# A change to a kernel

A Trainium2 kernel in raw Bass. Each change is traced through the code before it is run; then its result is given, and at the end why.

## The inputs

From the reference program:

~~~python
kernel_name = 'mk_flamingo_gated_d1_seqx_r4_68bb3c'
~~~

The reference program's inputs, by name, type and shape:

~~~text
x: float32 [16, 112, 512]
ctx_512: float32 [16, 375, 128]
g_xattn: float32 [1]
g_ffn: float32 [1]
L0_xattn_Wq: float32 [2048, 512]
L0_xattn_w_kc_q: float32 [16, 128, 384]
L0_xattn_w_kc_kv: float32 [16, 128, 128]
L0_xattn_W_qr: float32 [16, 384, 64]
L0_xattn_W_kr: float32 [16, 128, 64]
L0_xattn_Wo: float32 [512, 2048]
L0_ffn_gate_w: float32 [64, 512]
L0_ffn_gu_w: float32 [64, 256, 512]
L0_ffn_dp_w: float32 [64, 512, 128]
L0_ffn_sh_gate_w: float32 [128, 512]
L0_ffn_sh_up_w: float32 [128, 512]
L0_ffn_sh_down_w: float32 [512, 128]
L0_ffn_sh_gate1_w: float32 [1, 512]
~~~

## The kernel

This version passes the check below. Parts that the changes do not touch are left out, as marked.

~~~python
from contextlib import ExitStack
import numpy as np
import concourse.bass as bass
from concourse import mybir
F32 = mybir.dt.float32
F32R = mybir.dt.float32r
I32 = mybir.dt.int32
U32 = mybir.dt.uint32
ALU = mybir.AluOpType
ACT = mybir.ActivationFunctionType
AX_X = mybir.AxisListType.X
B, S, C = 16, 112, 512
L, D = 375, 128
H, K, Q, R = 16, 128, 384, 64
E, I, TOP = 64, 128, 8
EPS = 1e-5
P = 128
CJ = C // P
QC = 3
# ... lines 20 to 23 left out
GB = 4
NG = B // GB
GT = GB * S
ROWS = H * S
RT = ROWS // P
# ... lines 29 to 73 left out
NBK = -(-RT // 4)
TB = 4
TURN_LAG, ATTEND_LAG = 4, 2
ROPE_STEPS = ("cos", "sin left", "sin right", "add", "high", "low")
# ... lines 78 to 83 stand in the diff
START = {2: (0, 12, 20, 28), 1: (0, 9, 18, 28)}
SCATTERS = {"scatter low": range(TOP // 2), "scatter high": range(TOP // 2, TOP),
            **{f"scatter {k}": range(k, k + 1) for k in range(TOP)}}
NR = 16
R_TOP, R_LEFT, R_MASK, R_CHOSEN, R_SHIFT, R_EACH, R_RANKED, R_POS, R_COUNT = 1, 3, 4, 5, 6, 7, 12, 15, 16
# ... lines 89 to 93 left out
NF, NO, NX, NW, NV, NP = 3, 4, 8, 2, 4, 4
V_LATE_WEIGHTS, V_LATE_TOKENS = range(NV, NV + 6), range(NV + 6, NV + 9)
V_LATE = range(NV, NV + 9)
LAST_RING = [h for h in range(H) if h not in V_LATE]
# ... lines 98 to 103 left out
def left_over(g):
    return [*range((g + 1) * GB - LEFT[g], (g + 1) * GB)]
def slots(g, i):
    at = START[LEFT[g]][i]
    whole = {"turn": at + 2, "router": at + 4, "choose": at + 5, "rank": at + 7, "place": at + 8}
    if g:
        whole.update({f"scatter {k}": at + 9 + k for k in range(TOP)})
    return {"stats": max(0, at - 2), "norm": max(1, at - 1), **(whole if i < GB - LEFT[g] else {})}
def between(g, slot):
    if g == 0:
        return []
    if g == 2 and slot in BEHIND_FILL_AT:
        n = BEHIND_FILL_AT.index(slot)
# ... lines 117 to 120 left out
def held(p):
    if p == NG:
        return [B - 3, B - 2]
    return left_over(p - 1) if p else []
# ... lines 125 to 131 stand in the diff
LATE = {HALF + 1: ("norm", FIRST_LATE), HALF + 2: ("turn", FIRST_LATE), HALF + 3: ("norm", FIRST_LATE + 1),
        HALF + 4: ("router", FIRST_LATE), HALF + 5: ("choose", FIRST_LATE), HALF + 6: ("norm", FIRST_LATE + 2),
        HALF + 7: ("rank", FIRST_LATE), HALF + 8: ("place", FIRST_LATE), HALF + 9: ("scatter low", FIRST_LATE),
        HALF + 11: ("scatter high", FIRST_LATE)}
LAST = B - 1
END = [(step, LAST) for step in ("keep", "stats", "norm", "turn", "router", "choose", "rank", "place", "order",
# ... lines 138 to 140 left out
def rope_done(m):
    return ROPES * (m // QC) + (2, 4, 7)[m % QC]
def scaled_by(n):
    g, t = n // (GB * RT), n % (GB * RT) + 2
    if g == NG - 1 and HALF <= t:
        if n % 2 and t - HALF in POOL_FREE:
# ... lines 147 to 150 left out
for _n in range(B * RT):
    SCALED[_n] = scaled_by(_n), sum(scaled_by(m) == scaled_by(_n) for m in range(_n + 1))
def route_banks(b):
    if b == LAST:
# ... lines 155 to 163 stand in the diff
    return min(TB * blk + TB - 1, RT - 1)
def attend_at(t):
    i = t - TURN_LAG - ATTEND_LAG
# ... lines 167 to 169 left out
    return (b, tile // TB) if tile % TB == TB - 1 or tile == RT - 1 else None
# ... lines 171 to 177 left out
def rows_put(x):
    return sum(TILES[y][1] for y in range(x % NY, x + 1, NY))
def build(nc, a, out):
    with ExitStack() as ctx:
        def kept(name, shape, dt=F32):
            return ctx.enter_context(nc.sbuf_tensor(name, shape, dt))
        def sem(name):
            return ctx.enter_context(nc.semaphore(name))
        bank = [ctx.enter_context(nc.psum_tensor(f"bank{i}", [P, 512], F32)) for i in range(8)]
# ... lines 187 to 199 left out
        before = kept("before", [S, S])
# ... lines 201 to 220 left out
        tanh_g = kept("tanh_g", [P, 2])
# ... lines 222 to 228 left out
        def sb(name, shape, dt=F32):
            return att_ctx.enter_context(nc.sbuf_tensor(name, shape, dt))
        with ExitStack() as late_ctx:
            v_late = [[late_ctx.enter_context(nc.sbuf_tensor(f"v_late{h}{p}", [D, C], F32R)) for p in "hl"]
# ... lines 233 to 242 left out
        v_w = [[sb(f"v_w{i}{p}", [D, C], F32R) for p in "hl"] for i in range(2)]
# ... lines 244 to 246 left out
        with ExitStack() as late_ctx:
            v_late += [[late_ctx.enter_context(nc.sbuf_tensor(f"v_late{h}{p}", [D, C], F32R)) for p in "hl"]
# ... lines 249 to 256 left out
        row_max = sb("row_max", [P, NP])
# ... lines 258 to 273 left out
        with ExitStack() as turn_ctx:
            def turn_sb(name, shape, dt=F32):
                return turn_ctx.enter_context(nc.sbuf_tensor(name, shape, dt))
# ... lines 277 to 280 left out
        prob = [sb(f"prob{i}", [P, L]) for i in range(NP)]
        prob_t = [[sb(f"prob_t{i}{p}", [LP, LJ, TB * P], F32R) for p in "hl"] for i in range(2)]
        q_t = [sb(f"q_t{p}", [D, GB, H, S], F32R) for p in "hl"]
        def q_rows(part, b, at, width):
            return q_t[part][:, b % GB, :, :].rearrange("d h s -> d (h s)")[:, at:at + width]
        att_ctx.close()
        with ExitStack() as expert_ctx:
            def expert_sb(name, shape, dt=F32):
                return expert_ctx.enter_context(nc.sbuf_tensor(name, shape, dt))
# ... lines 290 to 331 left out
        s_v_late = sem("s_v_late")
# ... lines 333 to 338 left out
        s_vl = [sem(f"s_vl{i}") for i in range(NV)]
# ... lines 340 to 345 left out
        s_ql, s_rope, s_radd = sem("s_ql"), sem("s_rope"), sem("s_radd")
        s_qd, s_qd_hi, s_qd_lo = sem("s_qd"), sem("s_qd_hi"), sem("s_qd_lo")
        s_krope, s_kt, s_kt_hi, s_kt_lo = sem("s_krope"), sem("s_kt"), sem("s_kt_hi"), sem("s_kt_lo")
        s_score, s_max, s_exp, s_inv = sem("s_score"), sem("s_max"), sem("s_exp"), sem("s_inv")
        s_scaled = {who: sem(f"s_scaled_{who}") for who in ("act", "pool", "dve")}
# ... lines 351 to 356 stand in the diff
        s_base_st = [sem(f"s_base_st{i}") for i in range(2)]
        s_slots = [sem(f"s_slots{i}") for i in range(NROWS + 2)]
        s_blank = sem("s_blank")
# ... lines 360 to 370 left out
        lp = {n: sem(f"s_loop_{n}") for n in ("load", "found", "own", "next", "to", "rows", "turn", "turned",
                                              "gu", "tanh", "half", "inner", "down", "y", "stored")}
        s_loop_put = sem("s_loop_put_dma")
        s_sh_tr, s_sh_out, s_sh_tanh, s_sh_wt, s_sh_v, s_sh_w = s_qp, s_qd, s_hk_hi, s_qd_hi, s_hk_lo, s_qd_lo
        s_p_pair, s_p_add, s_p_sum, s_base_in = s_radd, s_xlow, s_x2, s_zero
        s_p_out, p_out_from = s_x[:NC], 16 * B // NX
        def wait_attention_over(eng):
            eng.wait_ge(s_route, NR * B)
# ... lines 379 to 397 left out
        def sync(sp):
# ... lines 399 to 434 left out
            def reload_wcq(n):
                if H <= n < NQ:
                    sp.wait_ge(s_ql, QC * (n - 1))
# ... lines 438 to 464 left out
            def store_v(h):
                sp.wait_ge(s_v_lo, h + 1)
                for p in range(2):
                    sp.dma_start(v_dram[h, p], v_w[h % 2][p][:].bitcast(F32)).then_inc(s_v_st[h % 2], 16)
            def load_v(n):
                if n < NG * H + len(LAST_RING):
                    h = n % H if n < NG * H else LAST_RING[n - NG * H]
                    if n >= NV:
                        sp.wait_ge(s_o, n - NV + 1)
# ... lines 474 to 477 left out
                    for p in range(2):
                        sp.dma_start(v_w[n % NV][p][:].bitcast(F32), v_dram[h, p]).then_inc(s_vl[n % NV], 16)
            def load_v_late():
# ... lines 481 to 485 left out
                for h in V_LATE:
                    for p in range(2):
                        sp.dma_start(v_late[h - V_LATE[0]][p][:].bitcast(F32), v_dram[h, p]).then_inc(s_v_late, 16)
# ... lines 489 to 495 left out
            def load_early():
                sp.wait_ge(s_o, NG * H)
# ... lines 498 to 504 left out
            def finish(step, b):
                if step == "norm":
                    sp.wait_ge(s_nm2, b + 1)
                    i = row_buffer(b)
                    sp.dma_start(xn2_dram[b * S:(b + 1) * S, :], rows[i][:, 0:C]).then_inc(s_xn2_st[i], 16)
                    sp.dma_start(base[b * S:(b + 1) * S, :], x_sb[b % NX][:]).then_inc(s_base_st[b // GB % 2], 16)
# ... lines 511 to 638 left out
            def load_parts(i):
                if i >= NC:
                    sp.wait_ge(s_p_pair, QC * NQ + i - NC + 1)
# ... lines 642 to 652 left out
        def tensor(pe):
            def products(out_ap, weights, moving, first, last):
                (wh, wl), (mh, ml) = weights, moving
                pe.matmul(out_ap, wh, mh, start=first, stop=False)
                pe.matmul(out_ap, wh, ml, start=False, stop=False)
                return pe.matmul(out_ap, wl, mh, start=False, stop=last)
            def turn_x(b):
                pe.wait_ge(s_nm1, b + 1)
                if b >= GB:
# ... lines 662 to 664 left out
                    if b % GB == 0 and b > GB:
                        pe.wait_ge(s_route, NR * (b - GB - LEFT[b // GB - 2]))
# ... lines 667 to 670 left out
            def turn_context(b):
# ... lines 672 to 678 left out
                elif b == B - GB + 1:
                    pe.wait_ge(s_route, NR * (B - GB - LEFT[NG - 2]))
# ... lines 681 to 685 left out
            def project(g, h):
# ... lines 687 to 691 left out
                    pe.wait_ge(s_wq_lo, n + 1)
                if h:
                    pe.wait_ge(s_hk_lo, n)
# ... lines 695 to 703 stand in the diff
                m.then_inc(s_qp, 1)
            def latent(g, h):
                n = g * H + h
# ... lines 707 to 709 left out
                    pe.wait_ge(s_wcq_hi, n + 1)
                    pe.wait_ge(s_wcq_lo, n + 1)
                pe.wait_ge(s_hk_lo, n + 1)
# ... lines 713 to 718 stand in the diff
                        pe.wait_ge(s_rope, rope_done(m - 4))
                    products(bank[1 + m % 4][0:QW, 0:GT], [w[:, c * QW:(c + 1) * QW] for w in wcq_s[n % 2]],
                             [x[:] for x in q_hk[h % 2]], True, True).then_inc(s_ql, 1)
            def fold_m(h):
# ... lines 723 to 725 left out
                for c in range(QC):
# ... lines 727 to 736 left out
            def to_context(g, h):
# ... lines 738 to 742 left out
                if h:
                    pe.wait_ge(s_qd_lo, n)
                for c in range(QC):
                    pe.wait_ge(s_radd, QC * n + c + 1)
                    m = pe.matmul(bank[5][:, 0:GT], m_w[n % NW][:, c, :], q_rope[h % 2][:, c, :],
                                  start=(c == 0), stop=(c == QC - 1))
                m.then_inc(s_qd, 1)
            def score_tile(g, b, t):
# ... lines 751 to 761 stand in the diff
                bk = 3 + n % 2
                who, value = SCALED[n]
                pe.wait_ge(s_scaled[who], value)
                if n >= 2:
                    pe.wait_ge(s_pt_lo, n - 1)
                if n == (B - GB) * RT + HALF - TURN_LAG:
                    pe.wait_ge(s_x2, B - GB + 1)
                    pe.wait_ge(s_x2t, B - GB)
                for j in range(LJ):
                    m = pe.transpose(bank[bk][0:LP, j * P:(j + 1) * P], prob[n % NP][:, j * LP:(j + 1) * LP], ident[:])
                m.then_inc(s_pt, 1)
            def attend(g, b, blk):
                n, width = b * NBK + blk, min(TB, RT - TB * blk) * P
                bk = 5 + n % 2
                pe.wait_ge(s_pt_lo, b * RT + block_end(blk) + 1)
                if blk == 0:
# ... lines 778 to 783 stand in the diff
                    pe.wait_ge(s_x2, B - 1)
                for j in range(LJ):
# ... lines 786 to 820 stand in the diff
                        pe.wait_ge(s_kt_lo, B)
                        pe.wait_ge(s_route, NR * b)
                    elif b in left_over(b // GB) or b > B - GB:
                        pe.wait_ge(s_x2t, b)
                    elif b < B - GB:
                        pe.wait_ge(s_route, NR * (b - 1) + R_RANKED)
                    for j in range(CJ):
                        m = pe.transpose(bank[turned][:, j * S:(j + 1) * S], rows[row_buffer(b)][:, j * P:(j + 1) * P],
                                         ident[0:S, 0:S])
                    m.then_inc(s_x2tr, 1)
                if step == "router":
                    pe.wait_ge(s_x2t, b + 1)
                    if 0 < b < B - GB and b not in left_over(b // GB):
                        pe.wait_ge(s_route, NR * (b - 1) + R_MASK)
                    if b in left_over(NG - 2):
                        pe.wait_ge(s_kt_lo, B)
                    for j in range(CJ):
                        m = pe.matmul(bank[logits][0:S, 0:E], xn2_t[:, j, :], token_w[:, j, 0:E],
# ... lines 839 to 844 stand in the diff
                if step == "order":
                    pe.wait_ge(s_route, NR * b + R_COUNT)
                    pe.matmul(bank[6][0:E, 0:P], count[:], ones[:], start=True, stop=True)
                    pe.matmul(bank[6][0:E, P:P + E], ones[:, 0:E], count[:], start=True, stop=True).then_inc(s_total, 1)
                    pe.wait_ge(s_ranked, 5)
                    pe.matmul(bank[7][:, 0:E], number[:], at_place[:], start=True, stop=True)
                    pe.matmul(bank[7][:, E:2 * E], total[:], at_place[:], start=True, stop=True).then_inc(s_total, 1)
# ... lines 852 to 854 left out
            for g in range(NG):
                for h in range(H + 2):
# ... lines 857 to 860 left out
                    if 1 <= h <= H:
                        latent(g, h - 1)
                    if g == 0 and h == CONTEXT_AT:
# ... lines 864 to 869 stand in the diff
                        fold_v(h - FOLD_AT)
                    for step, b in between(g, 2 * h + 1):
                        finish(step, b)
# ... lines 873 to 882 stand in the diff
                        turn_tile(g * GB + (t - TURN_LAG) // RT, (t - TURN_LAG) % RT)
# ... lines 884 to 896 stand in the diff
                size, tiles = TILES[x]
                pe.wait_ge(s_xg[x % NXE], 16 * (x // NXE + 1))
                for t in range(tiles):
# ... lines 900 to 933 left out
            def body(eng, r, x):
# ... lines 935 to 937 left out
                m.then_inc(lp["turn"], 1)
# ... lines 939 to 983 left out
        def vector(dve):
# ... lines 985 to 1003 left out
            def turn_context(b):
                high, low = kv_t[b % 2]
                dve.wait_ge(s_kt_hi, b + 1)
                dve.tensor_tensor(low[:, 0:L], bank[7][:, 0:L], high[:, 0:L], ALU.subtract).then_inc(s_kt_lo, 1)
# ... lines 1008 to 1019 left out
            def latent(n):
                rope, half = q_rope[n % 2], QW // 2
                for c in range(QC):
# ... lines 1023 to 1029 left out
                    if n >= 1:
                        dve.wait_ge(s_radd, QC * (n - 1) + other + 1)
                    src = bank[1 + m % 4][:, 0:GT].rearrange("p (b s) -> p b s", b=GB)
                    dve.tensor_tensor(rope[:, c, :].rearrange("p (b s) -> p b s", b=GB), src,
                                      cos_q[:, c, :].unsqueeze(1).to_broadcast([QW, GB, S]), ALU.mult).then_inc(s_rope, 1)
                    for at, to, size in ((0, 0, QW),) if c < 2 else ((0, half, half), (half, 0, half)):
                        table = sin_q[at:at + size, other, :].unsqueeze(1).to_broadcast([size, GB, S])
                        dve.tensor_tensor(q_sin[to:to + size, other, :].rearrange("p (b s) -> p b s", b=GB),
                                          src[at:at + size], table, ALU.mult).then_inc(s_rope, 1)
            def to_context(n):
                h = n % H
                dve.wait_ge(s_qd_hi, n + 1)
                dve.tensor_tensor(q_t[1][:, :, h, :], bank[5][:, 0:GT].rearrange("p (b s) -> p b s", b=GB),
                                  q_t[0][:, :, h, :], ALU.subtract).then_inc(s_qd_lo, 1)
            def score_tile(n):
                i = n % NP
# ... lines 1046 to 1052 stand in the diff
                if n >= NP:
                    who, value = SCALED[n - NP]
                    dve.wait_ge(s_scaled[who], value)
                dve.reciprocal(row_inv[:, i:i + 1], row_sum[:, i:i + 1]).then_inc(s_inv, 1)
            def normalise(n):
                i = n % NP
                if SCALED[n][0] == "dve":
                    dve.wait_ge(s_inv, n + 1)
                    dve.tensor_scalar(prob[i][:], prob[i][:], row_inv[:, i:i + 1], None, ALU.mult)\
                       .then_inc(s_scaled["dve"], 1)
            def split_low(b, t):
                n = b * RT + t
                high, low = (p[:, :, (t % TB) * P:(t % TB + 1) * P] for p in prob_t[(b * NBK + t // TB) % 2])
                dve.wait_ge(s_pt_hi, n + 1)
                dve.tensor_tensor(low, bank[3 + n % 2][0:LP, 0:LJ * P].rearrange("p (j r) -> p j r", j=LJ), high,
                                  ALU.subtract).then_inc(s_pt_lo, 1)
            def keep_context(b, blk):
                n, width = b * NBK + blk, min(TB, RT - TB * blk) * P
                dve.wait_ge(s_ctx_hi, n + 1)
                dve.tensor_tensor(q_rows(1, b, blk * TB * P, width), bank[5 + n % 2][:, 0:width],
                                  q_rows(0, b, blk * TB * P, width), ALU.subtract).then_inc(s_ctx_lo, 1)
            def stats_x2(b):
                st = ln_stats[b % GB]
                dve.wait_ge(s_x2, b + 1)
                if b >= GB:
                    dve.wait_ge(s_nm2, b - GB + 1)
                dve.bn_stats(st[:, 0:6], x_sb[b % NX][:]).then_inc(s_bn2, 1)
# ... lines 1080 to 1086 stand in the diff
                    if p == NG - 1:
# ... lines 1088 to 1096 stand in the diff
                row = rows[row_buffer(b)]
                dve.wait_ge(s_token, b + 1)
                if b:
                    dve.wait_ge(s_route, at)
                dve.max(top[:], lg).then_inc(s_route, 1)
                dve.wait_ge(s_route, at + R_TOP)
                dve.max_index(top_i[:], top[:], lg).then_inc(s_route, 1)
                dve.match_replace(out=left[:], in_to_replace=top[:], in_values=lg, imm_value=-3.4028235e38)\
                   .then_inc(s_route, 1)
                dve.wait_ge(s_route, at + R_LEFT)
                dve.tensor_tensor(mask[:], left[:], lg, ALU.not_equal).then_inc(s_route, 1)
                dve.tensor_copy(row[:, ID_AT:W_AT].rearrange("s (a k) -> s a k", a=2),
                                top_i[:].unsqueeze(1).to_broadcast([S, 2, TOP])).then_inc(s_route, 1)
                dve.tensor_scalar(small[:, 0:1], top[:, 0:1], -1.0, None, ALU.mult).then_inc(s_route, 1)
                dve.wait_ge(s_route, at + R_CHOSEN)
                each = [S, TOP, E]
                dve.tensor_tensor(scratch_e[:], expert[:].unsqueeze(1).to_broadcast(each),
                                  row[:, ID_AT:ID_AT + TOP].unsqueeze(2).to_broadcast(each), ALU.is_equal).then_inc(s_route, 1)
                dve.wait_ge(s_weigh, b + 1)
                dve.reciprocal(small[:, 2:3], small[:, 1:2]).then_inc(s_route, 1)
                dve.wait_ge(s_route, at + R_EACH + 1)
                dve.tensor_tensor(small[:, 3:4], small[:, 2:3], tanh_g[0:S, 1:2], ALU.mult).then_inc(s_route, 1)
                dve.wait_ge(s_route, at + R_EACH + 2)
                dve.tensor_scalar(row[:, W_AT:TO_AT], raised[:], small[:, 3:4], None, ALU.mult).then_inc(s_route, 1)
                dve.tensor_scalar(row[:, TO_AT:RW], own_row[:], float(b * S * KY), None, ALU.add).then_inc(s_route, 1)
            def put_in_place(b):
                at, ranks = NR * b, bank[route_banks(b)[2]][0:S, 0:E]
                dve.wait_ge(s_rank, b + 1)
                dve.tensor_tensor(rank_sb[:], ranks, expert_entries[:], ALU.add).then_inc(s_route, 1)
                dve.wait_ge(s_route, at + R_RANKED)
                dve.tensor_tensor(scratch_e[:], scratch_e[:], rank_sb[:].unsqueeze(1).to_broadcast([S, TOP, E]), ALU.mult)\
                   .then_inc(s_route, 1)
                dve.wait_ge(s_route, at + R_RANKED + 1)
                dve.tensor_reduce(place[:], scratch_e[:], AX_X, ALU.add).then_inc(s_route, 1)
                dve.wait_ge(s_route, at + R_RANKED + 2)
                dve.tensor_copy(pos_i[row_buffer(b)][:], place[:]).then_inc(s_route, 1)
                dve.tensor_tensor(count[:], count[:], mask[:], ALU.add).then_inc(s_route, 1)
            def finish(step, b):
                if step == "keep":
                    keep_x2(b)
                if step == "stats":
                    stats_x2(b)
                if step == "norm":
                    st = ln_stats[b % GB]
                    i, earlier = row_buffer(b), row_before(b)
                    if earlier is not None:
                        dve.wait_ge(s_x2tr, earlier + 1)
                        dve.wait_ge(s_xn2_st[i], 16 * row_uses(earlier))
                        dve.wait_ge(s_slots[i], 16 * TOP * row_uses(earlier))
                    dve.wait_ge(s_rs2, 2 * (b + 1))
                    dve.tensor_scalar(rows[i][:, 0:C], x_sb[b % NX][:], st[:, 6:7], st[:, 0:1], ALU.subtract, ALU.mult)\
                       .then_inc(s_nm2, 1)
                if step == "choose":
                    choose(b)
                if step == "place":
                    put_in_place(b)
                if step == "order":
                    dve.wait_ge(s_total, 1)
                    dve.tensor_copy(total[:], bank[6][0:E, 0:P]).then_inc(s_ranked, 1)
                    dve.tensor_tensor(key_own[:], bank[6][0:E, 0:1], lower_own[:], ALU.add).then_inc(s_ranked, 1)
                    dve.tensor_tensor(key[:], bank[6][0:E, P:P + E], lower_first[:], ALU.add).then_inc(s_ranked, 1)
                    dve.wait_ge(s_ranked, 3)
                    dve.tensor_scalar(left[0:E, :], key[:], key_own[:], 0.0, ALU.is_gt, ALU.add, accum_out=place_of[:])\
                       .then_inc(s_ranked, 1)
                    dve.wait_ge(s_ranked, 4)
                    dve.tensor_scalar(at_place[:], expert[0:E, :], place_of[:], None, ALU.is_equal).then_inc(s_ranked, 1)
                    dve.wait_ge(s_total, 2)
                    dve.tensor_copy(order[:], bank[7][0:1, 0:E]).then_inc(s_order, 1)
                    dve.tensor_copy(order_f[:], bank[7][:, 0:E]).then_inc(s_order, 1)
            dve.wait_ge(s_first, 32)
            for part in (*kv_t[0], *kv_t[1]):
                dve.tensor_scalar(part[:, L:L + 1], ident[:, 0:1], 0.0, None, ALU.mult).then_inc(s_pad, 1)
# ... lines 1169 to 1177 left out
            for g in range(NG):
                for h in range(H + 2):
# ... lines 1180 to 1185 left out
                    if 1 <= h <= H:
                        latent(g * H + h - 1)
                    if g == 0 and h == CONTEXT_AT:
# ... lines 1189 to 1194 stand in the diff
                        finish(step, b)
                if g == 0:
                    fold_v(H - 1)
                    dve.wait_ge(s_late, LATE_LOADED)
                for t in range(GB * RT + ALL_LAGS):
# ... lines 1200 to 1206 stand in the diff
                            choose(b)
                            put_in_place(b)
                        project_out(NG - 1)
                    if g == NG - 1 and LATE.get(t):
                        finish(*LATE.get(t))
                    if attend_at(t - 1):
                        b, blk = attend_at(t - 1)
                        keep_context(g * GB + b, blk)
                    if 0 <= t - 2 < GB * RT:
                        normalise(n - 2)
                    if 0 <= t - TURN_LAG < GB * RT:
                        split_low(g * GB + (t - TURN_LAG) // RT, (t - TURN_LAG) % RT)
# ... lines 1219 to 1237 left out
            dve.tensor_scalar(excess[:], excess[:], (TR - 1) / 2, 1.0 / TR, ALU.add, ALU.mult).then_inc(s_rounds, 1)
            dve.wait_ge(s_rounds, 2)
            dve.tensor_reduce(most[:, 0:1], excess[:], AX_X, ALU.max).then_inc(s_rounds, 1)
            dve.wait_ge(s_rounds, 3)
            dve.tensor_scalar(most[:, 1:2], most[:, 0:1], ROUND, -ROUND, ALU.add, ALU.add).then_inc(s_rounds, 1)
# ... lines 1243 to 1246 left out
            def turn(x):
# ... lines 1248 to 1261 left out
            def inner(x):
# ... lines 1263 to 1270 left out
                dve.scalar_tensor_tensor(both, half, 0.5, bank[4][:, 0:cap], ALU.mult, ALU.mult).then_inc(s_inner, 1)
# ... lines 1272 to 1277 left out
            def find_own(x):
# ... lines 1279 to 1287 left out
                dve.scalar_tensor_tensor(found[0:size, 0:n, :], row[:, :, ID_AT:W_AT], order_f[0:size, x:x + 1],
                                         row[:, :, W_AT:RW], ALU.is_equal, ALU.mult).then_inc(s_own, 1)
# ... lines 1290 to 1300 left out
            dve.tensor_scalar(l_room, bank[7][0:1, E:2 * E], float(-TR), 0.0, ALU.add, ALU.max).then_inc(s_rounds, 1)
            dve.tensor_scalar(l_first, bank[7][0:1, 0:E], float(SPAN), None, ALU.mult).then_inc(s_rounds, 1)
# ... lines 1303 to 1305 left out
            dve.tensor_tensor(starts[:], l_at, l_first, ALU.add).then_inc(s_rounds, 1)
# ... lines 1307 to 1313 left out
            def body(eng, r, x):
                row, at_x = x_g[0][0:TR, 0, :], bass.ds(x, 1)
                take(eng, "load", 32)
                eng.scalar_tensor_tensor(found[0:TR, 0, :], row[:, ID_AT:W_AT], order_f[0:TR, at_x], row[:, W_AT:RW],
                                         ALU.is_equal, ALU.mult).then_inc(lp["found"], 1)
# ... lines 1319 to 1322 left out
                eng.tensor_tensor(l_to[:], l_own[:, 1:2], spare[0:TR, 3 * NY:], ALU.max).then_inc(lp["to"], 1)
# ... lines 1324 to 1326 left out
                eng.tensor_tensor(starts[:, at_x], l_at[:, at_x], l_first[:, at_x], ALU.add).then_inc(lp["to"], 1)
                take(eng, "to", 2)
                eng.nop().then_inc(lp["rows"], 1)
                take(eng, "tanh")
                eng.scalar_tensor_tensor(e_half[0][:, 0:TR], e_tanh[0][:, 0:TR], 1.0, bank[2][:, 0:TR], ALU.add,
                                         ALU.mult).then_inc(lp["half"], 1)
                take(eng, "half")
                eng.scalar_tensor_tensor(e_inner[0][:, 0:TR], e_half[0][:, 0:TR], 0.5, bank[3][:, 0:TR], ALU.mult,
                                         ALU.mult).then_inc(lp["inner"], 1)
            behind_loop(dve, body)
            def shared_product(i):
# ... lines 1338 to 1342 left out
                dve.scalar_tensor_tensor(sh_v[i % 2][:], sh_t[i % 2][:], 1.0, gate, ALU.add, ALU.mult).then_inc(s_sh_v, 1)
# ... lines 1344 to 1348 left out
            def add_six(i):
                k = p_in[i % NC]
                dve.wait_ge(s_p_in[i % NC], 16 * (i // NC + 1))
                dve.tensor_tensor(k[:, 0:4, :], k[:, 0:4, :], k[:, 4:8, :], ALU.add).then_inc(s_p_add, 1)
                dve.wait_ge(s_p_add, B + 2 * i + 1)
                dve.tensor_tensor(k[:, 0:2, :], k[:, 0:2, :], k[:, 2:4, :], ALU.add).then_inc(s_p_add, 1)
            def add_base(i):
                o = p_sum[i % NC]
                dve.wait_ge(s_p_pair, QC * NQ + i + 1)
                dve.wait_ge(s_sh_out, NQ + i + 1)
                dve.tensor_tensor(o[:], o[:], bank[5 + i % 3][:], ALU.add).then_inc(s_p_sum, 1)
            AHEAD = 2
            dve.tensor_scalar(tanh_quarter[:], tanh_g[:, 1:2], 0.25, None, ALU.mult).then_inc(s_pad, 1)
# ... lines 1362 to 1369 left out
        def scalar(act):
# ... lines 1371 to 1376 left out
            def high_context(b):
                act.wait_ge(s_krope, 6 * b + 4)
                if b >= 2:
                    act.wait_ge(s_ctx, NBK * (b - 1))
                act.activation(kv_r[b % 2][0][:], kv_full[:], ACT.Copy).then_inc(s_krope, 1)
            def turn_context(b):
# ... lines 1383 to 1385 left out
                act.activation(kv_t[b % 2][0][:, 0:L], bank[7][:, 0:L], ACT.Copy).then_inc(s_kt_hi, 1)
# ... lines 1387 to 1393 left out
            def split_wcq(n):
                if n < H:
                    act.wait_ge(s_wcq_ld[n % NW], 16 * (n // NW + 1))
                    if n >= 2:
                        act.wait_ge(s_ql, QC * (n - 1))
                        act.wait_ge(s_wcq_st[n % 2], 32 * (n // 2))
                    act.activation(wcq_s[n % 2][0][:], wcq[n % NW][:], ACT.Copy).then_inc(s_wcq_hi, 1)
            def project(n):
                act.wait_ge(s_qp, n + 1)
                if n >= 2:
                    act.wait_ge(s_ql, QC * (n - 1))
                act.activation(q_hk[n % 2][0][:], bank[0][:, 0:GT], ACT.Copy).then_inc(s_hk_hi, 1)
            def to_context(n):
                g, h = divmod(n, H)
                act.wait_ge(s_qd, n + 1)
                if h == 0 and g:
                    act.wait_ge(s_o, g * H)
                act.activation(q_t[0][:, :, h, :], bank[5][:, 0:GT].rearrange("p (b s) -> p b s", b=GB), ACT.Copy)\
                   .then_inc(s_qd_hi, 1)
            def fold_m(h):
# ... lines 1414 to 1417 left out
                act.activation(m_w[h % NW][:], bank[6][0:QW, 0:QC * D].rearrange("p (c d) -> p c d", d=D), ACT.Copy)\
                   .then_inc(s_m_copy, 1)
            def exponentials(n):
                i = n % NP
                act.wait_ge(s_max, n + 1)
# ... lines 1423 to 1429 stand in the diff
                if SCALED[n][0] == "act":
                    act.wait_ge(s_inv, n + 1)
                    act.activation(prob[i][:], prob[i][:], ACT.Copy, scale=row_inv[:, i:i + 1])\
                       .then_inc(s_scaled["act"], 1)
            def split_high(b, t):
                n, blk = b * RT + t, b * NBK + t // TB
                act.wait_ge(s_pt, n + 1)
                if blk >= 2:
                    act.wait_ge(s_ctx, blk - 1)
                act.activation(prob_t[blk % 2][0][:, :, (t % TB) * P:(t % TB + 1) * P],
                               bank[3 + n % 2][0:LP, 0:LJ * P].rearrange("p (j r) -> p j r", j=LJ), ACT.Copy)\
                   .then_inc(s_pt_hi, 1)
            def keep_context(b, blk):
                n, width = b * NBK + blk, min(TB, RT - TB * blk) * P
                act.wait_ge(s_ctx, n + 1)
                act.activation(q_rows(0, b, blk * TB * P, width), bank[5 + n % 2][:, 0:width], ACT.Copy)\
                   .then_inc(s_ctx_hi, 1)
            def fold_v(h):
# ... lines 1448 to 1450 left out
                act.activation(v_w[h % 2][0][:], bank[7][:], ACT.Copy).then_inc(s_v_hi, 1)
            def finish(step, b):
                if step == "turn":
                    act.wait_ge(s_x2tr, b + 1)
                    if b:
                        act.wait_ge(s_token, b)
                    act.activation(xn2_t[:], bank[route_banks(b)[0]][:, 0:CJ * S].rearrange("p (j s) -> p j s", j=CJ),
                                   ACT.Copy).then_inc(s_x2t, 1)
                if step == "choose":
                    act.wait_ge(s_route, NR * b + R_SHIFT)
                    act.activation(raised[:], top[:], ACT.Exp, bias=small[:, 0:1], accum_out=small[:, 1:2])\
                       .then_inc(s_weigh, 1)
# ... lines 1463 to 1465 left out
            for g in range(NG):
                for h in range(H + 2):
# ... lines 1468 to 1473 left out
                    if g == 0 and h == CONTEXT_AT - 1:
                        high_context(0)
                    if g == 0 and h == CONTEXT_AT:
# ... lines 1477 to 1482 stand in the diff
                        fold_v(h - FOLD_AT)
                    for step, b in between(g, 2 * h + 1):
                        finish(step, b)
                if g == 0:
                    act.wait_ge(s_late, LATE_LOADED)
                    act.activation(tanh_g[:], gates[:], ACT.Tanh).then_inc(s_tanh, 1)
                for t in range(GB * RT + ALL_LAGS):
                    n = g * GB * RT + t
                    if g == NG - 1 and t == HALF:
                        for b in held(NG - 1):
                            finish("turn", b)
                            finish("choose", b)
                    if g == NG - 1 and LATE.get(t):
                        finish(*LATE.get(t))
                    if attend_at(t - 1):
                        b, blk = attend_at(t - 1)
# ... lines 1499 to 1505 stand in the diff
                    if t < GB * RT:
                        b, i = g * GB + t // RT, t % RT
                        if i == 7 and b + GB < B:
                            turn_x(b + GB)
                        if ROPE_AT.get(i) == "high" and b + 1 < B:
# ... lines 1511 to 1513 left out
                for b in held(g if g < NG - 1 else NG):
                    finish("turn", b)
                    finish("choose", b)
            for step, b in END:
                finish(step, b)
            act.wait_ge(s_route, NR * B)
            def turn(x):
# ... lines 1521 to 1596 left out
        def gpsimd(pool):
            def spread(st, s_bn, s_rs, b):
                pool.wait_ge(s_bn, 2 * (b + 1))
                pool.tensor_scalar(st[:, 0:1], st[:, 7:8], EPS, None, ALU.add).then_inc(s_rs, 1)
# ... lines 1601 to 1607 left out
            def rope_context(b, step):
                hd = D // 2
                if step == "cos":
# ... lines 1611 to 1616 left out
                    pool.tensor_tensor(kv_full[:], kv_raw[:], cos_k[:], ALU.mult).then_inc(s_krope, 1)
                if step == "sin left":
                    pool.tensor_tensor(kv_tmp[:, :, 0:hd], kv_raw[:, :, hd:D], sin_k[:, :, 0:hd], ALU.mult).then_inc(s_krope, 1)
                if step == "sin right":
                    pool.tensor_tensor(kv_tmp[:, :, hd:D], kv_raw[:, :, 0:hd], sin_k[:, :, hd:D], ALU.mult).then_inc(s_krope, 1)
                if step == "add":
                    pool.wait_ge(s_krope, 6 * b + 3)
                    pool.tensor_tensor(kv_full[:], kv_full[:], kv_tmp[:], ALU.add).then_inc(s_krope, 1)
# ... lines 1625 to 1628 left out
            def latent(n):
                o = q_rope[n % 2]
                for c in range(QC):
                    pool.wait_ge(s_rope, ROPES * n + (4, 4, 7)[c])
                    pool.tensor_tensor(o[:, c, :], o[:, c, :], q_sin[:, c, :], ALU.add).then_inc(s_radd, 1)
# ... lines 1634 to 1639 left out
            def project_out(p):
                if p == NG - 1:
                    for b in PASSES[p]:
                        spread(ln_stats[b % GB], s_bn2, s_rs2, b)
            def finish(step, b):
                if step == "stats":
                    spread(ln_stats[b % GB], s_bn2, s_rs2, b)
                for k in SCATTERS.get(step, ()):
                    i = row_buffer(b)
                    if k % (TOP // 2) == 0:
                        pool.wait_ge(s_route, NR * b + R_POS)
                        pool.wait_ge(s_zero, 16 * E)
                    pool.indirect_dma_start(slot_rows, bass.IndirectOffsetOnAxis(ap=pos_i[i][:, k:k + 1], axis=0),
                                            rows[i][:], None).then_inc(s_slots[i], 16)
# ... lines 1654 to 1712 left out
            def body(eng, r, x):
# ... lines 1714 to 1717 left out
                eng.nop().then_inc(lp["stored"], 1)
            behind_loop(pool, body)
            for i in range(CT):
# ... lines 1721 to 1724 left out
                pool.tensor_tensor(p_sum[i % NC][:], k[:, 0, :], k[:, 1, :], ALU.add).then_inc(s_p_pair, 1)
# ... lines 1726 to 1764 left out
~~~

## The check

Each version is built for the chip and then run in the instruction-level simulator with its race detector on. The run must end, and the outputs must be finite and agree with the reference within bounds. A version can fail by a data race, a semaphore race, a deadlock, NaN or inf, wrong values, a read of memory that it has not written, or a refusal by the build. The simulator fills memory that was never written with NaN and refuses most reads of bytes that still belong to an earlier tile. The race detector takes semaphore waits and drains, with what follows from them, as order. Queue order serves between TensorE's matmuls and transposes, except in the row-tile case below; on another engine it does not order a compute instruction's write after an earlier compute instruction's read, whatever the distance. It also counts as data races, when nothing orders them, two engines on one PSUM bank and 32-partition quadrant, reads included; two matmuls from different row tiles of one tiling mode into one bank and quadrant; and two Pool instructions in which different Q7 cores both read or both write the same 16 partitions, the cores being counted from each operand's start partition. A wait on an engine's compute instruction covers its earlier compute instructions. Most reads of SBUF or PSUM bytes last written under another tensor's name are refused, padding included.

## Change 1, to the kernel above

~~~diff
--- before.py
+++ after.py
@@ -78,6 +78,9 @@
 ROPE_AT = {5 + n: step for n, step in enumerate(ROPE_STEPS)}
 ALL_LAGS = TURN_LAG + ATTEND_LAG + 1
 HALF = (GB - 1) * RT + ALL_LAGS
+EARLY_SCORES = 3
+OUT_BANK = (7, 0, 1, 2)
+EARLY_HEADS = ({1: (0,), 3: (1,)}, {1: (0, 1), 3: (2, 3)})
 PASSES = [tuple(range(g * GB, (g + 1) * GB)) for g in range(NG - 1)] + [(B - 4, B - 3, B - 2), (B - 1,)]
 STORE_LAG = 4
 LEFT = (2, 2, 1, 0)
@@ -125,7 +128,7 @@
 def beside(p, h):
     at = {NG - 1: ({"turn": 0, "router": 2, "rank": 6},),
           NG: ({"turn": 0, "router": 1, "rank": 5}, {"turn": 3, "router": 6, "rank": 11})}.get(
-              p, ({"turn": 0, "router": 1, "rank": 3}, {"turn": 2, "router": 4, "rank": 7}))
+              p, ({"turn": 2, "router": 3, "rank": 5}, {"turn": 4, "router": 6, "rank": 9}))
     return [(step, b) for b, heads in zip(held(p), at) for step, head in heads.items() if head == h]
 LATE_LOADED = 16 * 13
 FIRST_LATE = B - GB
@@ -155,9 +158,21 @@
         return 4, 5, 3
     if b in left_over(NG - 2):
         return 3, 7, 7
-    if b in left_over(b // GB) or b in held(NG):
+    if b in held(NG):
         return 0, 1 + b % 2, 3
+    if b in left_over(b // GB):
+        return 3, 5 + b % 2, 4
     return 7, 7 if b >= B - GB else 6, 7
+def out_bank(b):
+    return OUT_BANK[b % GB] if b < B - GB else 4 + b % GB
+def score_bank(n):
+    return n % (GB * RT) % 3
+def blocks_for(h):
+    return ((h + 1) * S - 1) // (TB * P) + 1
+def heads_in(t):
+    return min(H, (t * P + P - 1) // S + 1)
+def early_heads(g, t):
+    return EARLY_HEADS[g == NG - 1].get(t - GB * RT, ())
 def x_bank(b):
     return 4 + b if b < GB else 7
 def block_end(blk):
@@ -351,6 +366,7 @@
         s_pt, s_pt_hi, s_pt_lo = sem("s_pt"), sem("s_pt_hi"), sem("s_pt_lo")
         s_ctx, s_ctx_hi, s_ctx_lo = sem("s_ctx"), sem("s_ctx_hi"), sem("s_ctx_lo")
         s_v_hi, s_v_lo, s_o, s_x2 = sem("s_v_hi"), sem("s_v_lo"), sem("s_o"), sem("s_x2_made")
+        s_out = sem("s_out")
         s_x2tr, s_x2t, s_route = sem("s_x2tr"), sem("s_x2t"), sem("s_route")
         s_token, s_rank, s_weigh = sem("s_token"), sem("s_rank"), sem("s_weigh")
         s_xn2_st = [sem(f"s_xn2_st{i}") for i in range(NROWS + 2)]
@@ -695,9 +711,7 @@
                 else:
                     pe.wait_ge(s_xlow, (g + 1) * GB)
                     if g:
-                        pe.wait_ge(s_exp, g * GB * RT)
-                    if g >= 2:
-                        pe.wait_ge(s_route, NR * (g - 1) * GB)
+                        pe.wait_ge(s_x2, (g - 1) * GB + OUT_BANK.index(0) + 1)
                 for j in range(CJ):
                     m = products(bank[0][:, 0:GT], [w[:, j, :] for w in wq_s[n % 2]],
                                  [x[:, j, :, :].rearrange("p b s -> p (b s)") for x in xn_t], j == 0, j == CJ - 1)
@@ -713,6 +727,8 @@
                 if h == 0 and g:
                     pe.wait_ge(s_pt_lo, g * GB * RT)
                     pe.wait_ge(s_x2, g * GB)
+                    if g >= 2:
+                        pe.wait_ge(s_route, NR * (g - 1) * GB)
                 for c in range(QC):
                     m = QC * n + c
                     if m >= 4:
@@ -751,11 +767,14 @@
                 n = b * RT + t
                 if t == 0:
                     pe.wait_ge(s_kt_lo, b + 1)
-                    if b % GB == 0:
-                        pe.wait_ge(s_qd_lo, (g + 1) * H)
-                if n >= 3:
+                if b % GB == 0:
+                    pe.wait_ge(s_qd_lo, g * H + heads_in(t))
+                if b % GB == 0 and t < EARLY_SCORES:
+                    if t:
+                        pe.wait_ge(s_rope, rope_done(QC * (g + 1) * H - 5 + t))
+                else:
                     pe.wait_ge(s_exp, n - 2)
-                products(bank[n % 3][:, 0:L + 1], [q_rows(p, b, t * P, P) for p in range(2)],
+                products(bank[score_bank(n)][:, 0:L + 1], [q_rows(p, b, t * P, P) for p in range(2)],
                          [k[:] for k in kv_t[b % 2]], True, True).then_inc(s_score, 1)
             def turn_tile(b, t):
                 n = b * RT + t
@@ -778,6 +797,8 @@
                     pe.wait_ge(s_krope, 6 * (b + 1))
                 if n >= 2:
                     pe.wait_ge(s_ctx_lo, n - 1)
+                if b % GB == 0 and blk == 0:
+                    pe.wait_ge(s_qd_lo, (g + 1) * H)
                 if b % GB == 0 and blk == 0 and g:
                     pe.wait_ge(s_route, NR * (g * GB - LEFT[g - 1]))
                 if n == (B - 1) * NBK:
@@ -786,35 +807,46 @@
                     m = products(bank[bk][:, 0:width], [k[:, j, :] for k in kv_r[b % 2]],
                                  [p[:, j, 0:width] for p in prob_t[n % 2]], j == 0, j == LJ - 1)
                 m.then_inc(s_ctx, 1)
-            def project_out(p):
+            def out_head(p, h):
                 batches = PASSES[p]
-                pe.wait_ge(s_ctx_lo, NBK * (batches[-1] + 1))
-                if p < NG - 1:
-                    pe.wait_ge(s_pt_lo, RT * (batches[-1] + 1))
+                if p == NG - 1:
+                    if h == 0:
+                        pe.wait_ge(s_ctx_lo, NBK * (batches[-1] + 1))
+                        pe.wait_ge(s_pt_lo, RT * batches[0] + HALF - TURN_LAG)
+                else:
+                    pe.wait_ge(s_ctx_lo, NBK * batches[-1] + blocks_for(h))
+                if p < NG - 1 and h == 0:
+                    pe.wait_ge(s_exp, RT * (batches[-1] + 1))
                     pe.wait_ge(s_kt_lo, batches[-1] + 2)
                     pe.wait_ge(s_xlow, batches[-1] + GB + 1)
-                elif p == NG - 1:
-                    pe.wait_ge(s_pt_lo, RT * batches[0] + HALF - TURN_LAG)
+                if p == NG and h == 0:
+                    pe.wait_ge(s_exp, RT * B)
+                    pe.wait_ge(s_route, NR * (B - GB + 1))
+                for step, b in beside(p, h):
+                    finish(step, b)
+                if p == NG and h in V_LATE:
+                    pe.wait_ge(s_v_late, 32 * len(V_LATE))
+                    v_h = v_late[h - V_LATE[0]]
                 else:
-                    pe.wait_ge(s_route, NR * (B - GB + 1))
-                for h in range(H):
-                    for step, b in beside(p, h):
-                        finish(step, b)
-                    if p == NG and h in V_LATE:
-                        pe.wait_ge(s_v_late, 32 * len(V_LATE))
-                        v_h = v_late[h - V_LATE[0]]
-                    else:
-                        n = p * H + h if p < NG else p * H + LAST_RING.index(h)
-                        pe.wait_ge(s_vl[n % NV], 32 * (n // NV + 1))
-                        v_h = v_w[n % NV]
-                    for b in batches:
-                        m = products(bank[4 + b % GB][0:S, :], [q[:, b % GB, h, :] for q in q_t],
-                                     [v[:] for v in v_h], h == 0, h == H - 1)
+                    n = p * H + h if p < NG else p * H + LAST_RING.index(h)
+                    pe.wait_ge(s_vl[n % NV], 32 * (n // NV + 1))
+                    v_h = v_w[n % NV]
+                for b in batches:
+                    m = products(bank[out_bank(b)][0:S, :], [q[:, b % GB, h, :] for q in q_t],
+                                 [v[:] for v in v_h], h == 0, h == H - 1)
+                    if h == H - 1:
+                        m.then_inc(s_out, 1)
+                if h == H - 1:
+                    pe.nop().then_inc(s_o, 1)
+                else:
                     m.then_inc(s_o, 1)
             def finish(step, b):
                 turned, logits, ranks = route_banks(b)
                 if step == "turn":
                     pe.wait_ge(s_nm2, b + 1)
+                    if b in left_over(b // GB) and b < B - GB - LEFT[NG - 2]:
+                        pe.wait_ge(s_pt_lo, RT * (b // GB + 2) * GB)
+                        pe.wait_ge(s_ctx_lo, NBK * (b // GB + 2) * GB)
                     if b % GB == 0 and b < B - GB:
                         pe.wait_ge(s_x2, b + GB)
                     elif b == B - GB:
@@ -839,6 +871,8 @@
                                       start=(j == 0), stop=(j == CJ - 1))
                     m.then_inc(s_token, 1)
                 if step == "rank":
+                    if b == held(NG)[0]:
+                        pe.wait_ge(s_pt_lo, RT * B)
                     pe.wait_ge(s_route, NR * b + R_MASK)
                     pe.matmul(bank[ranks][0:S, 0:E], before[:], mask[:], start=True, stop=False)
                     pe.matmul(bank[ranks][0:S, 0:E], ones[:, 0:S], count[:], start=False, stop=True).then_inc(s_rank, 1)
@@ -864,6 +898,8 @@
                         turn_context(0)
                     for step, b in between(g, 2 * h):
                         finish(step, b)
+                    for t in {H: (0,), H + 1: (1, 2)}.get(h, ()):
+                        score_tile(g, g * GB, t)
                     if h >= 2:
                         to_context(g, h - 2)
                     if g == 0 and h >= FOLD_AT:
@@ -873,10 +909,11 @@
                 if g == 0:
                     pe.wait_ge(s_late, LATE_LOADED)
                 for t in range(GB * RT + ALL_LAGS):
-                    if t < GB * RT:
+                    if EARLY_SCORES <= t < GB * RT:
                         score_tile(g, g * GB + t // RT, t % RT)
                     if g == NG - 1 and t == HALF:
-                        project_out(NG - 1)
+                        for h in range(H):
+                            out_head(NG - 1, h)
                     if g == NG - 1 and LATE.get(t):
                         finish(*LATE.get(t))
                     if 0 <= t - TURN_LAG < GB * RT:
@@ -884,13 +921,16 @@
                     if attend_at(t):
                         b, blk = attend_at(t)
                         attend(g, g * GB + b, blk)
+                    for h in early_heads(g, t):
+                        out_head(g if g < NG - 1 else NG, h)
                     if t < GB * RT:
                         b, i = g * GB + t // RT, t % RT
                         if i == 7 and b + GB < B:
                             turn_x(b + GB)
                         if i == 11 and b + 1 < B:
                             turn_context(b + 1)
-                project_out(g if g < NG - 1 else NG)
+                for h in range(max(h for heads in EARLY_HEADS[g == NG - 1].values() for h in heads) + 1, H):
+                    out_head(g if g < NG - 1 else NG, h)
             for step, b in END:
                 finish(step, b)
             def turn(x):
@@ -1046,7 +1086,7 @@
                 dve.wait_ge(s_score, n + 1)
                 if n >= NP:
                     dve.wait_ge(s_exp, n - NP + 1)
-                dve.tensor_reduce(row_max[:, i:i + 1], bank[n % 3][:, 0:L], AX_X, ALU.max, negate=True).then_inc(s_max, 1)
+                dve.tensor_reduce(row_max[:, i:i + 1], bank[score_bank(n)][:, 0:L], AX_X, ALU.max, negate=True).then_inc(s_max, 1)
             def reciprocals(n):
                 i = n % NP
                 dve.wait_ge(s_exp, n + 1)
@@ -1080,7 +1120,6 @@
                 dve.wait_ge(s_bn2, 2 * b + 1)
                 dve.bn_aggr(st[:, 6:8], st[:, 0:6]).then_inc(s_bn2, 1)
             def project_out(p):
-                dve.wait_ge(s_o, (p + 1) * H)
                 for b in PASSES[p]:
                     if b != LAST:
                         keep_x2(b)
@@ -1088,9 +1127,10 @@
                         stats_x2(b)
             def keep_x2(b):
                 x = x_sb[b % NX]
+                dve.wait_ge(s_out, b + 1)
                 if b == 0:
                     dve.wait_ge(s_tanh, 1)
-                dve.scalar_tensor_tensor(x[:], bank[4 + b % GB][0:S, :], tanh_g[0:S, 0:1], x[:], ALU.mult, ALU.add)\
+                dve.scalar_tensor_tensor(x[:], bank[out_bank(b)][0:S, :], tanh_g[0:S, 0:1], x[:], ALU.mult, ALU.add)\
                    .then_inc(s_x2, 1)
             def choose(b):
                 at, lg = NR * b, bank[route_banks(b)[1]][0:S, 0:E]
@@ -1189,6 +1229,9 @@
                         turn_context(0)
                     for step, b in between(g, 2 * h):
                         finish(step, b)
+                    if h == H + 1:
+                        for t in range(EARLY_SCORES):
+                            score_tile(g * GB * RT + t)
                     if h >= 2:
                         to_context(g * H + h - 2)
                     for step, b in between(g, 2 * h + 1):
@@ -1200,7 +1243,7 @@
                     n = g * GB * RT + t
                     if 0 <= t - 2 < GB * RT:
                         reciprocals(n - 2)
-                    if t < GB * RT:
+                    if EARLY_SCORES <= t < GB * RT:
                         score_tile(n)
                     if g == NG - 1 and t == HALF:
                         for b in held(NG - 1):
@@ -1423,7 +1466,7 @@
                 if n >= NP:
                     act.wait_ge(s_pt, n - NP + 1)
                     act.wait_ge(s_inv, n - NP + 1)
-                act.activation(prob[i][:], bank[n % 3][:, 0:L], ACT.Exp, bias=row_max[:, i:i + 1],
+                act.activation(prob[i][:], bank[score_bank(n)][:, 0:L], ACT.Exp, bias=row_max[:, i:i + 1],
                                accum_out=row_sum[:, i:i + 1]).then_inc(s_exp, 1)
             def normalise(n):
                 i = n % NP
@@ -1477,6 +1520,9 @@
                         turn_context(0)
                     for step, b in between(g, 2 * h):
                         finish(step, b)
+                    if h == H + 1:
+                        for t in range(EARLY_SCORES):
+                            exponentials(g * GB * RT + t)
                     if h >= 2:
                         to_context(g * H + h - 2)
                     if g == 0 and h >= FOLD_AT:
@@ -1499,7 +1545,7 @@
                         keep_context(g * GB + b, blk)
                     if 0 <= t - TURN_LAG < GB * RT:
                         split_high(g * GB + (t - TURN_LAG) // RT, (t - TURN_LAG) % RT)
-                    if 0 <= t - 1 < GB * RT:
+                    if EARLY_SCORES <= t - 1 < GB * RT:
                         exponentials(n - 1)
                     if 0 <= t - 2 < GB * RT:
                         normalise(n - 2)
~~~

### Trace

1. Hunks in order.
- Constants: `EARLY_SCORES = 3`, `OUT_BANK`, `EARLY_HEADS` per kind of group.
- `beside`: the default schedule moves to heads 2 and later. The entries for NG-1 and NG stay.
- `route_banks`: `held(NG)` is tested before `left_over(b // GB)`, whose batches move to banks 3, 5/6, 4. New helpers `out_bank`, `score_bank`, `blocks_for`, `heads_in`, `early_heads`.
- New semaphore `s_out`.
- `project`: bank 0 now waits on `s_x2`. `latent`: the removed `s_route` wait moves here.
- PE `score_tile`: partial `s_qd_lo` wait, `s_rope` waits for tiles 1 and 2, bank by `score_bank`.
- `attend`: full `s_qd_lo` wait for block 0.
- `project_out` becomes `out_head(p, h)`, with `s_out` on the last head and `s_o` there on a nop.
- `finish("turn")` and `finish("rank")`: extra `s_pt_lo` and `s_ctx_lo` waits.
- PE fill loop: scores for tiles 0, 1, 2. PE tile loop: early heads inside it, the rest after it.
- DVE and ACT: score and exponential of three tiles at h = H+1. `keep_x2` waits on `s_out`.

2. Sizes: RT = 1792/128 = 14, GB*RT = 56, ALL_LAGS = 7, HALF = 3*14+7 = 49, NBK = 4. The tile loop runs t = 0..62.

3. Early scores, group 0. Tile 0 needs `heads_in(0)` = 127//112+1 = 2 heads, tile 1 needs 3, tile 2 needs 4, and tile 13 needs 16. The waits match the columns read. Banks 0, 1, 2: tile 1 waits `rope_done(44)` and tile 2 `rope_done(45)`. Latent m = 44 sits in bank 1+0 = 1 and m = 45 in bank 2, so both last readers are covered. Bank 0 was read by the `s_hk` copies, and `latent` already waited on `s_hk_lo` at n+1. Tile 3 waits `s_exp` 1, which is tile 0 leaving bank 0.

4. Does the early work block the fill? PE at h=16 issues score 0, then `to_context(14)`. At h=17 it issues scores 1 and 2, then `to_context(15)`. DVE and ACT at h=17 take the three tiles before `to_context(15)`. PE scores 1 and 2 wait only for heads 0..3 and for DVE's `latent` work of h=15 and h=16. In group 1, n = 56..58 wait on `s_pt` and `s_inv` of n-3 = 53..55, all issued in group 0. Nothing circular appears.

5. `s_out`: each batch's last head increments once, in order 0..15, since `PASSES` are ascending and pass 4 is (15,). `keep_x2(b)` waits b+1. Other batches' increments cannot stand in for it, as one queue makes them in order.

6. `pe.nop().then_inc(s_o, 1)` at head 15: the PSUM page says that an increment on a nop is not a completion signal, as the sequencer only waits for dispatch. `load_v` and ACT `to_context` rely on `s_o` before overwriting `v_w` and `q_t`. On silicon that is unsafe. The stated check, however, is read here as saying that a wait on an engine's compute instruction covers its earlier compute instructions. This remains a possible race, not a certain one.

7. Banks for groups 0 to 2. Head 0 runs at t=57 into banks 7, 0, 1, 2. `s_exp` at RT*(last+1) frees 0..2, and `s_kt_lo` and `s_xlow` free 7. `s_ctx_lo` at NBK*last+blocks_for(0) = +1 covers the head's rows; blocks_for(15) = 1791//512+1 = 4. Attends use 5/6 and transposes 3/4, so they are disjoint. The next `project` waits for `s_x2` at (g-1)*GB+2, the batch in bank 0, and `latent` waits for all four. Beside steps begin at head 2, after the loop, and the turn there waits for the full `s_pt_lo` and `s_ctx_lo`. For held batches 2 and 3 in pass 1 these are 14*8 = 112 and 32, both reached before.

8. Last group. `early_heads(3, 57)` gives heads (0, 1) and `early_heads(3, 59)` gives (2, 3), with p = NG = 4. Head 0 waits `s_ctx_lo` 61: block 0 of batch 15 is attended at t = 6+45 = 51, so it is met. `s_exp` 224 comes from ACT at t=56. `s_route` 208 needs batch 12 placed: rank at t = HALF+7 = 56 on PE, place at DVE t = 57 ahead of anything that needs a later PE trip. Head 0 passes these waits.

9. Beside steps inside those early heads. `held(4)` is [13, 14] and the entry is `({"turn": 0, "router": 1, "rank": 5}, {"turn": 3, ...})`, which the diff did not move. Thus `out_head(4, 0)` runs `finish("turn", 13)`: `s_nm2` 14 comes from `LATE` at t=52 and `s_x2t` 13 from batch 12's turn. This passes, and the transpose goes to bank 0.
Then, still at t=57, `out_head(4, 1)` runs `finish("router", 13)`, whose first line is `pe.wait_ge(s_x2t, b + 1)`, value 14.

10. Who makes `s_x2t` 14? Up to that value only ACT's `finish("turn", b)` increments it, once per batch, so batch 13 is needed. ACT calls come from `between`, from `held(NG - 1)` = [11] at t = HALF, from `LATE` (turn only for batch 12), and from `for b in held(g if g < NG - 1 else NG)`, which follows the whole tile loop. Could `between` hold batch 13? It runs in the fill, before group 3's attention, so batch 13 has no result to turn. `END` concerns batch 15 and comes later still. Hence ACT turns batch 13 only after its own t = 62.

11. Can ACT reach that point while PE is blocked at t = 57? PE's `turn_tile` at t=57 was local tile 53, n = 168+53 = 221, raising `s_pt` to 222. ACT at t = 58 calls `split_high` for local tile 54: `act.wait_ge(s_pt, n + 1)` = 223. That increment belongs to PE's t = 58, behind the blocked router wait. ACT waits for PE and PE waits for ACT.

12. Is there another route? ACT's queue is strict FIFO and PE's waits are in program order; the PE reorder window only pulls weight loads ahead. In the old code `project_out(NG)` ran after all PE tiles, so ACT could finish its loop first. With the early heads inside the loop that is gone. Group 0 has no beside steps, and groups 1 and 2 escape because their beside schedule was shifted to head 2 and later.

13. `rank` for batch 13 at head 5 and router 14 at head 6 lie after the loop and would close by themselves. The cycle arises already at head 1. The lines left out around `fold` and `turn_context` do not bear on it.

14. Weighing: the nop-signalled `s_o` is a possible race that the check's own rule appears to cover. The cycle between the PE router wait for `s_x2t` 14 at t=57 and the ACT wait for `s_pt` 223 at t=58 holds on every schedule. The forecast is that the last group stops with PE, ACT and then DVE waiting for ever.

Verdict before the run: it deadlocks (chance of passing: 4 in 100).

### Result

The version failed with a semaphore race.

~~~text
SemaphoreRace: PE (I-5149) increments semaphore 186:s_o from 15 to 16 and is not ordered after SP (I-558)'s wait for it >= 13, which can be met by PE (I-5106) (incremented it to 13) and also by this update: on hardware the wait may pass after either.
~~~

## Trying a fix

Step 6 found it: I-5149 is `pe.nop().then_inc(s_o, 1)`, unordered after I-5106's 13. The sixteenth increment goes on the final matmul; `s_out` then covers only batches before each pass's last. Steps 9 to 11 name a separate cycle, mended in `beside`.

~~~diff
--- before.py
+++ after.py
@@ -128,5 +128,5 @@
 def beside(p, h):
     at = {NG - 1: ({"turn": 0, "router": 2, "rank": 6},),
-          NG: ({"turn": 0, "router": 1, "rank": 5}, {"turn": 3, "router": 6, "rank": 11})}.get(
+           NG: ({"turn": 0, "router": 4, "rank": 8}, {"turn": 6, "router": 9, "rank": 14})}.get(
               p, ({"turn": 2, "router": 3, "rank": 5}, {"turn": 4, "router": 6, "rank": 9}))
     return [(step, b) for b, heads in zip(held(p), at) for step, head in heads.items() if head == h]
@@ -835,10 +835,7 @@
                     m = products(bank[out_bank(b)][0:S, :], [q[:, b % GB, h, :] for q in q_t],
                                  [v[:] for v in v_h], h == 0, h == H - 1)
-                    if h == H - 1:
+                    if h == H - 1 and b != batches[-1]:
                         m.then_inc(s_out, 1)
-                if h == H - 1:
-                    pe.nop().then_inc(s_o, 1)
-                else:
-                    m.then_inc(s_o, 1)
+                m.then_inc(s_o, 1)
             def finish(step, b):
                 turned, logits, ranks = route_banks(b)
@@ -1128,5 +1125,9 @@
             def keep_x2(b):
                 x = x_sb[b % NX]
-                dve.wait_ge(s_out, b + 1)
+                ends = [batches[-1] for batches in PASSES]
+                if b in ends:
+                    dve.wait_ge(s_o, H * (ends.index(b) + 1))
+                else:
+                    dve.wait_ge(s_out, b + 1 - sum(e < b for e in ends))
                 if b == 0:
                     dve.wait_ge(s_tanh, 1)
~~~

Every `s_o` increment now comes from a matmul, in completion order. `s_out` counts 3, 3, 3, 2 and 0 per pass, and `keep_x2` waits for matching values; batches 3, 7, 11, 14 and 15 use `s_o`. Router 13 and turn 14 now follow the tile loop, so ACT can reach its held turns. The new risks are the two counts and left-out SP load lines that could hide another cycle; both appear smaller than the faults closed. Chance of passing: 77 in 100.

The patched version passed the check.

The run confirms that `s_o` incremented by matmuls and the split counts of `s_out` satisfy the check; the patched version was not run on a chip. The patch cures the race and keeps the early heads. It gives up router 13 and turn 14 beside the last tiles, while turn 13 stays at head 0. No run tested the `beside` hunk alone, so the cycle is recounted from code and not proven by a run.

## Why change 1 failed

The deciding rule is in the Trainium skill, on its page "PSUM — Partial Sum Buffer": the sequencer waits only for earlier instructions to be dispatched, so an increment on a nop is no completion signal. Before the change, `m.then_inc(s_o, 1)` stood on a matmul at every head, head 15 included, so the increments followed completion.

In the first pass the nop can fire while the matmuls of heads 12 to 14 are unfinished. With 12 increments in, the nop alone supplies the value of `sp.wait_ge(s_o, n - NV + 1)` for n = 16. That wait guards the reload of `v_w[0]`, which head 12 reads (12 % 4 = 0).

By the same page a chip is exposed too: `v_w` could be overwritten under head 12.

The trace in hindsight. Step 6 quoted the right line and the right page, then set the finding aside by reading the check's rule as "a wait on an engine's compute instruction covers its earlier compute instructions". That rule speaks of an engine's compute instruction, and a nop is a sequencer instruction. The step also did not count `s_o` against the reload of `v_w`, where the first group already shows the fault. It also called the reuse of `q_t` unsafe, which the code does not bear out: ACT `to_context` first waits for `s_qd`, whose matmuls follow PE `latent`'s wait for `s_x2` at `g * GB`, and `keep_x2` raises that only after `s_out`, which sits on head 15's matmuls. Step 14 repeated the dismissal and ranked a last-group hang above a fault in pass 0.

The cycle of steps 9 to 11 recounts correctly from the printed lines, but no run shows it, as the race was reported first. The patched version does not have it: in the entry for `NG` only the turn of batch 13 stays at head 0, and its router moves to head 4, the first head after the loop.

To carry over. When a change moves a semaphore increment from an engine instruction to a nop, and neither a wait that covers that engine's earlier instructions nor an explicit drain stands before the nop, treat it as able to fire before those instructions complete, and count whether it can supply the value that any waiter on that semaphore takes for an earlier instruction's increment.
